# A change to a kernel

A Trainium2 kernel in raw Bass. Each change is traced through the code before it is run; then its result is given, and at the end why.

## The inputs

The reference program's inputs, by name, type and shape:

~~~text
L0_attn_x: float32 [32, 512, 256]
L0_attn_dn_g: float32 [256]
L0_attn_dn_b: float32 [256]
L0_attn_gates_w: float32 [256, 768]
L0_attn_gates_b: float32 [768]
L0_attn_lr_w: float32 [256, 1]
L0_attn_lr_b: float32 [1]
L0_attn_out_w: float32 [256, 256]
L0_attn_out_b: float32 [256]
L0_attn_mn_g: float32 [256]
L0_attn_mn_b: float32 [256]
L0_attn_w1: float32 [256, 256]
L0_attn_b1: float32 [256]
L0_attn_w2: float32 [256, 256]
L0_attn_b2: float32 [256]
L0_ffn_w_gate: int32 [768, 256]
L0_ffn_w_up: int32 [768, 256]
L0_ffn_w_down: int32 [256, 768]
~~~

## The kernel

This version passes the check below. Parts that the changes do not touch are left out, as marked.

~~~python
from contextlib import ExitStack
import concourse.bass as bass
from concourse import mybir
ALU = mybir.AluOpType
ACT = mybir.ActivationFunctionType
F32 = mybir.dt.float32
F32R = mybir.dt.float32r
I32 = mybir.dt.int32
P = 128
EPS = 1e-5
QUANT = 1.0 / 127.0
SUB = 32
A0, A1, A2, S0, FG, FU, FO0, FO1 = range(8)
def wait(eng, sem, value):
    if isinstance(value, int) and value <= 0:
        return
    eng.wait_ge(sem, value)
def delta_block_kernel(nc, x, dn_g, dn_b, gates_w, gates_b, lr_w, lr_b, out_w, out_b, mn_g, mn_b,
                       w1, b1, w2, b2, w_gate, w_up, w_down, out):
    NS, T, C = x.shape
    H = w_gate.shape[0]
    TB, CB, HB = T // P, C // P, H // P
# ... lines 23 to 26 left out
    S_S, S_B, S_R1, S_SH, S_LR = range(5)
# ... lines 28 to 30 left out
    QPB = P // SUB
    assert TB == 4 and CB == 2 and NS % GROUP == 0 and NS >= 3
    xhT_d = nc.dram_tensor("xhT_scratch", [NS, P, 2 * CB * T], F32, kind="Internal").ap()
# ... lines 34 to 37 left out
    x_v = x.rearrange("n (j p) c -> n p j c", p=P)
# ... lines 39 to 46 left out
    with ExitStack() as ctx:
# ... lines 48 to 50 left out
        def sem(name):
            held.append(nc.alloc_semaphore(name=name))
            return held[-1]
# ... lines 54 to 59 left out
        ps = ctx.enter_context(nc.psum_tensor("ps", [P, 8, 512], F32))
# ... lines 61 to 78 left out
        xt = sb("xt", [P, TB, C])
        xh = sb("xh", [P, TB, C])
        xhT = sb("xhT", [P, 2, CB, T], F32R)
# ... lines 82 to 85 left out
        scal = sb("scal", [P, NS, 5, TB])
# ... lines 87 to 109 left out
        def split_matmul(pe, dst, a2, a_at, b2, b_at, start, stop, before=None, **kw):
# ... lines 111 to 119 left out
        ones = sb("ones", [P, P])
        def invert_start(eng, lanes, m):
            eng.memset(lanes[1][:, :], 0.0).then_inc(lanes[4], 1)
        def invert_step(eng, lanes, m, q):
# ... lines 124 to 127 left out
            if q == 0:
                eng.wait_ge(zeroed_, m + 1)
                eng.wait_ge(low_in, 16 * (m + 1))
                eng.reciprocal(inv_diag, low[:, 0:SUB * SUB:SUB + 1]).then_inc(dinv, 1)
                return
            if q == 1:
                eng.wait_ge(dinv, m + 1)
                eng.tensor_tensor(low3, low3, inv_diag.unsqueeze(2).broadcast_to([P, SUB, SUB]), ALU.mult).then_inc(scaled_, 1)
# ... lines 136 to 139 left out
            if half == 0:
                if j == 0:
                    eng.wait_ge(scaled_, m + 1)
                wait(eng, subd, m * (SUB - 1) + j)
                eng.tensor_tensor(t3, low3[:, j + 1:SUB, j:j + 1].broadcast_to([P, n, w]),
                                  inv3[:, j:j + 1, 0:w].broadcast_to([P, n, w]), ALU.mult).then_inc(prod, 1)
            else:
                eng.wait_ge(prod, m * (SUB - 1) + j + 1)
                eng.tensor_tensor(inv3[:, j + 1:SUB, 0:w], inv3[:, j + 1:SUB, 0:w], t3,
                                  ALU.subtract).then_inc(subd, 1)
        def invert_flip(eng, lanes, m, done):
            low, inv, subd = lanes[0], lanes[1], lanes[-1]
            eng.wait_ge(subd, (SUB - 1) * (m + 1))
            eng.tensor_copy(low[:, :].rearrange("p (r c) -> p r c", c=SUB),
                            inv[:, :].rearrange("p (r c) -> p c r", c=SUB)).then_inc(done, 1)
        def lane_sems(tag):
            return tuple(sem(what + tag) for what in ("low_in", "inv_zero", "dinv", "low_scaled", "prod", "subd"))
        def load_diag(sp, n, done):
            diag = bass.AP(tensor=gg_d.tensor, offset=gg_d[n].offset + OFF, ap=[[GW + 1, P], [P, TB], [1, 1]])
            with nc.allow_non_contiguous_dma(reason="one diagonal"):
                sp.dma_start(dg[:, :].unsqueeze(2), diag).then_inc(done, 16)
        def key_scales(pool, n, loaded_, n_loaded, made, count):
# ... lines 162 to 166 left out
            pool.tensor_tensor(r, dg[:, :], ri, ALU.mult).then_inc(made[1], 1)
            pool.tensor_tensor(l_, scal[:, n, S_LR, :], ri, ALU.mult)
# ... lines 169 to 174 stand in the diff
        gates_v = gates_w.rearrange("(k p) o -> p k o", p=P)
        def col(v):
# ... lines 177 to 180 left out
        with ExitStack() as pre:
            KW = C + 2
            wall = sb("wallk", [P, CB, KW], c=pre)
            brow = sb("browk", [1, 2], c=pre)
            diff = sb("diff", [P, CB], c=pre)
            diff_bc = sb("diff_bc", [P, CB, P], c=pre)
# ... lines 187 to 198 left out
            ones_set, zeroed, minus = sem("ones_set"), sem("zeroed"), sem("minus")
            diff_done, diff_bc_done = sem("diff_done"), sem("diff_bc_done")
            wg_done, kcol_ps, kcol_done = sem("wg_done"), sem("kcol_ps"), sem("kcol_done")
# ... lines 202 to 206 left out
            T0, P0, G0 = 0, 2, 4
            def setup_sp(sp):
                load_x(sp, 0)
                with nc.allow_non_contiguous_dma(reason="a few columns, once"):
                    sp.dma_start(wall[:, :, 0:C], gates_v[:, :, C:2 * C]).then_inc(loaded, 16)
# ... lines 212 to 215 left out
                    sp.dma_start(wall[:, :, C:C + 1], lr_w.rearrange("(k p) o -> p k o", p=P)).then_inc(loaded, 16)
                    sp.dma_start(brow[:, 0:1], row(lr_b)).then_inc(loaded, 16)
            def setup_pool(pool):
                pool.memset(wall[:, :, C:KW], 0.0).then_inc(pads, 1)
                pool.memset(brow[:, :], 0.0).then_inc(pads, 1)
                pool.memset(ones[:, :], 1.0).then_inc(ones_set, 1)
# ... lines 222 to 226 left out
                for a in range(QPB - 1):
                    pool.memset(upper[a * SUB:(a + 1) * SUB, (a + 1) * SUB:P], -1.0).then_inc(minus, 1)
                pool.wait_ge(minus, QPB - 1)
# ... lines 230 to 236 left out
                pool.wait_ge(id_done, 1)
            def setup_dve(dve):
# ... lines 239 to 259 stand in the diff
                                             in1=lrow[:, :], op0=ALU.mult, op1=ALU.add).then_inc(wlr_done, 1)
                dve.wait_ge(wlr_done, CB)
                for q in range(2):
                    dve.tensor_copy(pT0[q][:, :, 0:2], wlr[:, :, :]).then_inc(lr0_done, 1)
                for q in range(2):
                    dve.tensor_copy(pT2[q][0][:, :, 0:2], wlr[:, :, :]).then_inc(lr_hi, 1)
                dve.wait_ge(lr_hi, 2)
                for q in range(2):
                    dve.tensor_tensor(pT2[q][1][:, :, 0:2], wlr[:, :, :], pT2[q][0][:, :, 0:2].bitcast(F32),
                                      ALU.subtract).then_inc(lr_lo, 1)
            def s_bank():
                return ps[:, G0 + 1, :].rearrange("p (k c) -> p k c", c=C)
# ... lines 272 to 274 left out
            def setup_act(act):
                act.wait_ge(ones_set, 1)
                act.activation(spare[:, :], ones[:, 0:TB], ACT.Identity)
                act.wait_ge(wkT_ps, 1)
                act.wait_ge(kcol_done, 1)
                for o in range(CB):
                    act.activation(wkT[:, o, :], ps[:, G0, o * C:(o + 1) * C], ACT.Identity, scale=1.0,
# ... lines 282 to 285 left out
            def setup_pe(pe):
                pe.wait_ge(ones_set, 1)
                keep_busy(pe, G0 + 3, 14)
# ... lines 289 to 306 stand in the diff
                pe.matmul(ps[:, P0 + 1, 0:2], ones[0:1, :], brow[:, :], start=False, stop=True).then_inc(lrow_ps, 1)
                pe.wait_ge(wkT_ev, CB)
                for m in range(CB):
                    for o in range(CB):
                        mm = pe.matmul(ps[:, G0 + 1, m * C:(m + 1) * C], wkT[:, o, m * P:(m + 1) * P], wkT[:, o, :],
                                       start=(o == 0), stop=(o == CB - 1))
                mm.then_inc(s_ps, 1)
            xk = sb("xk", [P, 3, TB, C], c=pre)
# ... lines 315 to 318 left out
            xhTk2 = [(t[:, 0, :, :], t[:, 1, :, :]) for t in xhTk]
            xhT0 = [sb(f"xhT0{q}", [P, CB, P], c=pre) for q in range(3)]
# ... lines 321 to 327 stand in the diff
            g_ps, g_act, g_dve = sem("g_ps"), sem("g_act"), sem("g_dve")
            def load_x(sp, n):
                sp.dma_start(xk[:, n % 3, :, :], x_v[n]).then_inc(x_in[n % 3], 16)
            def store_xhT(sp, n):
                for k in range(CB):
                    sp.wait_ge(xhT_lo[k], n + 1)
                sp.dma_start(xhT_d[n], xhTk[n % 3][:, :, :, :].bitcast(F32).rearrange("p h k t -> p (h k t)")).then_inc(xhT_out[n % 3], 16)
            def store_gram(sp, n):
# ... lines 336 to 338 left out
                for a in range(QPB):
                    sp.dma_start(low_v[n][a], ggk[n % 2][a * SUB:(a + 1) * SUB, OFF:GW].rearrange("p (j c) -> p j c", c=P)
                                 [:, :, a * SUB:(a + 1) * SUB]).then_inc(low_out[n % 2], 16)
                sp.dma_start(gg_d[n], ggk[n % 2]).then_inc(gg_out[n % 2], 16)
# ... lines 343 to 356 stand in the diff
                    if n < INTS_FIRST:
                        load_weights(sp, n)
# ... lines 359 to 361 left out
                        load_low(sp)
                    if n == INV_LAST + 1:
# ... lines 364 to 369 stand in the diff
                for j in range(TB):
                    bn = dve.bn_stats(bst[:, 0, j, :], xk[:, n % 3, j, :])
# ... lines 372 to 377 left out
                agg.then_inc(mv_done, 1)
            def dve_xhT(dve, n):
                for k in range(CB):
# ... lines 381 to 388 stand in the diff
            grams = ps[:, G0:G0 + TB, :]
            def blocks(n):
                return ggk[n % 2].rearrange("p (j c) -> p j c", c=P)
            def stored(eng, n):
                wait(eng, gg_out[n % 2], 16 * (n // 2))
                wait(eng, low_out[n % 2], 16 * QPB * (n // 2))
            def act_g(act, n):
# ... lines 396 to 399 left out
                act.activation(scal[:, n, S_LR, 2:4].unsqueeze(2), grams[:, 2:4, 0:1], ACT.Copy).then_inc(g_act, 1)
            def dve_g(dve, n):
# ... lines 402 to 407 left out
                dve.tensor_copy(scal[:, n, S_LR, 0:2].unsqueeze(2), grams[:, 0:2, 0:1]).then_inc(g_dve, 1)
            def keys_dve(dve):
# ... lines 410 to 426 stand in the diff
                    if n == INV_FIRST - 1:
                        for q in range(2):
# ... lines 429 to 431 left out
            def act_xhT(act, n):
                wait(act, xhT_out[n % 3], 16 * (n // 3))
                for k in range(CB):
# ... lines 435 to 450 stand in the diff
            def keys_act(act):
                make_xh(act, 0)
                act_s(act)
                act_xhT(act, 0)
                make_xh(act, 1)
# ... lines 456 to 464 stand in the diff
                act_g(act, NS - 2)
                act_g(act, NS - 1)
            def norms(pool, n):
                m, v = mv[:, n % 2, :, 0], mv[:, n % 2, :, 1]
                L = [lns[:, q, :] for q in range(4)]
                s_, b_, r1, sh = (scal[:, n, q, :] for q in (S_S, S_B, S_R1, S_SH))
                pool.wait_ge(mv_done, n + 1)
                pool.tensor_scalar(L[0], v, 1.0 + EPS, EPS * EPS, ALU.mult, ALU.add).then_inc(lstep[0], 1)
# ... lines 473 to 475 left out
                pool.tensor_tensor(L[1], s_, m, ALU.mult).then_inc(lstep[2], 1)
                pool.wait_ge(lstep[2], n + 1)
                pool.tensor_scalar(b_, L[1], -1.0, 1.0, ALU.mult, ALU.add).then_inc(ln_done, 1)
                pool.tensor_scalar(L[2], v, EPS, None, ALU.add).then_inc(lstep[3], 1)
# ... lines 480 to 482 left out
                pool.tensor_tensor(L[3], m, r1, ALU.mult).then_inc(lstep[5], 1)
                pool.wait_ge(lstep[5], n + 1)
                pool.tensor_scalar(sh, L[3], -1.0, None, ALU.mult).then_inc(ln_rest, 1)
            def keys_pool(pool):
                for n in range(3):
                    norms(pool, n)
                for n in range(NS):
# ... lines 490 to 492 left out
                    if n == INV_FIRST - 2:
                        invert_start(pool, lanes0, 0)
                    for q in range(2 + INV_EACH * (n - INV_FIRST), 2 + INV_EACH * (n - INV_FIRST + 1)):
                        if 2 <= q < INV_STEPS:
                            invert_step(pool, lanes0, 0, q)
                        elif q == INV_STEPS:
# ... lines 499 to 505 stand in the diff
                for k in range(CB):
                    for j in range(TB):
                        mm = pe.transpose(ps[:, T0 + k, j * P:(j + 1) * P], xh[:, j, k * P:(k + 1) * P], ident[:, :])
                    mm.then_inc(xhT_ps[k], 1)
            def pe_pT(pe, n):
                for m in range(CB):
                    wait(pe, pT_lo[m], n)
                    split_matmul(pe, ps[:, P0 + m, :], s2, [(slice(None), k, slice(m * P, (m + 1) * P)) for k in range(CB)],
                                 xhTk2[n % 3], [(slice(None), k, slice(None)) for k in range(CB)], True, True,
                                 before=None if m else lambda k: pe.wait_ge(xhT_lo[k], n + 1)).then_inc(pT_ps[m], 1)
            def pe_gram(pe, n):
                wait(pe, g_act, n)
                wait(pe, g_dve, n)
# ... lines 519 to 526 left out
                for k in range(CB):
                    pe.matmul(ps[:, G0, 0:2 + P], xhT0[n % 3][:, k, :], pT0[n % 2][:, k, :], start=(k == 0), stop=(k == CB - 1))
                row(3, 0, 2 + P, 2 + C, C).then_inc(g_ps, 1)
            def keys_pe(pe):
                pe_xhT(pe, 0)
                pe.wait_ge(s_lo, 1)
                for n in range(NS):
# ... lines 534 to 537 left out
                        pe.wait_ge(lr_lo, 2)
                        pe.wait_ge(lr0_done, 2)
# ... lines 540 to 555 stand in the diff
            qcol = sb("qcol", [P, QV // P], c=pre)
            mcol = sb("mcol", [P, 3, CB], c=pre)
            wo = sb("wo", [P, CB, C], c=pre)
            w1raw = sb("w1raw", [P, CB, C], c=pre)
            borow = sb("borow", [P, C], c=pre)
            wscaled = sb("wscaled", [P, CB, QV], c=pre)
# ... lines 562 to 570 left out
            w_shift_ps, w_shift_done, bqv_done = sem("w_shift_ps"), sem("w_shift_done"), sem("bqv_done")
            tq_ps, tq_done, vo_ps, vo_done = sem("tq_ps"), sem("tq_done"), sem("vo_ps"), sem("vo_done")
            qk_ps, qk_done = sem("qk_ps"), sem("qk_done")
            b1_ps, b1_sb, b1_done, w1_done, bo_done = sem("b1_ps"), sem("b1_sb"), sem("b1_done"), sem("w1_done"), sem("bo_done")
# ... lines 575 to 579 left out
            def piece(q):
                return ps[:, T0 + 1, q * P:(q + 1) * P]
# ... lines 582 to 587 left out
            def store_inv(sp):
                sp.wait_ge(flipped0, 1)
                sp.dma_start(inv_slot[0], lanes0[1][:, :]).then_inc(inv_out, 16)
                sp.dma_start(invT_slot[0], lanes0[0][:, :]).then_inc(inv_out, 16)
# ... lines 592 to 615 left out
                sp.dma_start(dst, src).then_inc(ints_in, 16)
            def load_first(sp):
# ... lines 618 to 626 stand in the diff
                    for a in range(QPB):
                        sp.dma_start(t[a * SUB:(a + 1) * SUB, :, a * SUB:(a + 1) * SUB], v[0][a]).then_inc(first_in, 16)
            def finish_sp(sp):
                for q in range(3):
                    sp.wait_ge(xhT_out[q], 16 * ((NS + 2 - q) // 3))
                sp.wait_ge(w_loaded, LOADS * 16)
                sp.wait_ge(ints_in, 16 * (INTS + 1))
                sp.wait_ge(first_in, 16 * FIRST)
                store_gram(sp, NS - 2)
# ... lines 636 to 642 stand in the diff
                if floats <= q < floats + 3:
                    dst, src = ((wgf, wgi), (wuf, wui), (wdf, wdi))[q - floats]
# ... lines 645 to 651 left out
            def prep_pool(pool, q):
                if q == 2:
                    pool.wait_ge(b1_sb, 1)
                    pool.tensor_tensor(b1f[:, :], b1w[:, :], mcol[:, 2, :], ALU.add).then_inc(b1_done, 1)
            def prep_act(act, q):
                if q == -1:
                    act.wait_ge(w_loaded, LOADS * 16)
                    for k in range(CB):
                        act.activation(wscaled[:, k, :], wqv[:, k, :], ACT.Identity, scale=dcol[:, 0, k:k + 1],
# ... lines 661 to 663 left out
                    act.activation(bo_bc[:, :], borow[:, :], ACT.Copy, scale=1.0 / C).then_inc(bo_done, 1)
                if q == 1:
# ... lines 666 to 672 stand in the diff
                    act.wait_ge(tq_ps, q - 1)
                    for o in range(CB):
                        op = act.activation((wqT, wvT)[q - 2][:, o, :], ps[:, T0 + 1, o * C:(o + 1) * C], ACT.Identity, scale=1.0,
# ... lines 676 to 688 left out
            def prep_evicted(pe, q):
                if 0 <= q < SPLIT_AT:
                    done, count = ((w_shift_done, 1), (b1_sb, 1), (tq_done, 1), (tq_done, 2), (vo_done, 1), (qk_done, 1))[q]
                    pe.wait_ge(done, count)
            def prep_pe(pe, q):
                if 0 <= q < SPLIT_AT:
# ... lines 695 to 711 stand in the diff
                        for k in range(CB):
                            c0 = (q - 2) * C + m * P
                            mm = pe.transpose(piece(CB * m + k), wscaled[:, k, c0:c0 + P], ident[:, :])
                    mm.then_inc(tq_ps, 1)
                if q == 4:
                    pe.wait_ge(tq_done, 2)
                    for m in range(CB):
                        for h in range(2):
                            for k in range(CB):
                                mm = pe.matmul(piece(2 * m + h), wvT[:, k, m * P:(m + 1) * P], wo[:, k, h * P:(h + 1) * P],
# ... lines 722 to 756 left out
        with ExitStack() as mc:
# ... lines 758 to 767 left out
            m2 = mb("m2", [P, CB, C])
            m22 = pair("m2", [P, CB, C], c=mc)
# ... lines 770 to 780 left out
            lanes = (mb("low", [P, SUB * SUB]), mb("inv", [P, SUB * SUB]), mb("tmp", [P, SUB // 2 * SUB // 2])) + lane_sems("")
            inv_out = sem("inv_out")
            INV_EACH = 10
            assert INV_EACH * (GROUP - 1) > INV_STEPS and SLOTS >= 3
            inv_in, gg_in, xhT_in, dg_in, xin, out_st = sem("inv_in"), sem("gg_in"), sem("xhT_in"), sem("dg_in"), sem("xin"), sem("out_st")
# ... lines 786 to 793 left out
            m2_ps, m2_sum, m2_hi, m2_ev = sem("m2_ps"), sem("m2_sum"), sem("m2_hi"), sem("m2_ev")
# ... lines 795 to 829 left out
            with nc.Block() as block:
# ... lines 831 to 949 left out
                def pe_body(pe, i, att, mlp, down, m, r):
# ... lines 951 to 1067 left out
                    if i == 0:
                        keep_busy(pe, S0, 6)
# ... lines 1070 to 1074 left out
                    if i == 0:
                        keep_busy(pe, S0, 9)
                    if mlp:
                        pe_gate_up(pe, i, 2)
# ... lines 1079 to 1085 stand in the diff
                        pe_gate_up(pe, i, 4)
                        pe_gate_up(pe, i, 5)
# ... lines 1088 to 1105 left out
                def act_hi(act, dst, banks, src, done, n):
                    for k in range(CB):
                        act.wait_ge(src[k], n)
                        act.activation(dst[:, k, :], ps[:, banks[k], :], ACT.Copy).then_inc(done[k], 1)
                def act_relu(act, i, m, dst, done):
# ... lines 1111 to 1114 left out
                    act.activation(dst[:, m, :], ps[:, (FU, S0)[m], :], ACT.Relu, bias=b1f[:, m:m + 1]).then_inc(done[m], 1)
# ... lines 1116 to 1121 left out
                def act_body(act, i, att, mlp, down, m, r):
# ... lines 1123 to 1136 left out
                    if att:
                        wait(act, xin, i * 16)
                        wait(act, rho_made[2], i)
# ... lines 1140 to 1218 left out
                def masked(dve, i):
                    dve.wait_ge(pT_ps, i + 1)
                    dve.tensor_tensor(p1[0:REST, :, SUB:P], levels(A0, REST, slice(0, REST)),
                                      upper[0:REST, SUB:P].unsqueeze(1).broadcast_to([REST, TB, REST]), ALU.mult).then_inc(pT_ev, 1)
                def row_block(dve, i, f):
                    src_ps, done = ((xa_ps, xa_ev), (xb_ps, xb_ev), (x128_ps, x128_ev))[f - 1]
                    dve.wait_ge(src_ps, TB * (i + 1))
                    rows = slice(f * SUB, (f + 1) * SUB)
                    for j in range(TB):
                        op = dve.tensor_copy(xinv[rows, j, 0:f * SUB], ps[j * SUB:(j + 1) * SUB, row_bank(f), 0:f * SUB])
                    op.then_inc(done, 1)
# ... lines 1230 to 1238 left out
                def dve_eps(dve, n_done, mv_, mvd, ls, done):
                    dve.wait_ge(mvd, n_done)
                    dve.tensor_scalar(ls[:, 0, :], mv_[:, :, 1], EPS, None, ALU.add).then_inc(done, 1)
                def dve_x2(dve, i, half, *rows):
# ... lines 1243 to 1246 left out
                    for j in rows or (2 * half, 2 * half + 1):
                        dve.scalar_tensor_tensor(out=x2s[i % 2][:, j, :], in0=xa2[:, j, :], scalar=scal[:, i - 1, S_SH, j:j + 1],
                                                 in1=ps[:, FO0 + half, (j % 2) * C:(j % 2 + 1) * C],
                                                 op0=ALU.add, op1=ALU.add).then_inc(x2_ev[j], 1)
# ... lines 1251 to 1259 left out
                def dve_up(dve, i, h):
# ... lines 1261 to 1267 left out
                    dve.tensor_tensor(hf[:, h % 2, :], ps[:, up_bank(h), :], sg[:, h % 2, :], ALU.mult).then_inc(hf_ev[h], 1)
                def dve_rest(dve, lo, whole, hi, hi_done, n_done, done):
                    dve.wait_ge(hi_done, n_done)
                    dve.tensor_tensor(lo, whole, hi.bitcast(F32), ALU.subtract).then_inc(done, 1)
# ... lines 1272 to 1281 left out
                def dve_out(dve, i, half):
# ... lines 1283 to 1285 left out
                    if i <= NS:
                        down = ps[:, (FG, FU)[half], :].rearrange("p (j c) -> p j c", c=C)
                    else:
                        down = ps[:, (A0, FO0)[half]:(A0, FO0)[half] + 2, 0:C]
                    dve.scalar_tensor_tensor(
                        out=ot[:, 2 * half:2 * half + 2, :], in0=down, scalar=QUANT * QUANT,
                        in1=x2s[(i - 1) % 2][:, 2 * half:2 * half + 2, :],
                        op0=ALU.mult, op1=ALU.add).then_inc(ot_ev[half], 1)
                def bank3(bank):
                    return ps[:, bank, :].rearrange("p (k c) -> p k c", c=C)
                def dve_invert(dve, m, r, first, end):
                    if r is not None:
                        for q in range(INV_EACH * r + first, min(INV_EACH * r + end, INV_STEPS + 1)):
                            if q < INV_STEPS:
                                invert_step(dve, lanes, m, q)
# ... lines 1301 to 1320 stand in the diff
                        if down:
                            row_block(dve, i, 2)
                        if i == 0:
                            row_block(dve, i, 3)
                        wait(dve, gg_in, i * 16)
                        after(dve, w_ps[0], i)
                        dve.tensor_copy(gl2[0][:, :], gg[:, 0:OFF]).then_inc(gl_hi, 1)
                        if i > 0:
                            row_block(dve, i, 3)
# ... lines 1330 to 1357 left out
                    if mlp:
                        dve.wait_ge(ln3_done, i)
                        after(dve, xh3_rest, i - 1)
                        dve.scalar_tensor_tensor(out=sc3[:, 1, :], in0=mv3[:, :, 0], scalar=-1.0, in1=sc3[:, 0, :],
                                                 op0=ALU.mult, op1=ALU.mult).then_inc(ln3_shift, 1)
# ... lines 1363 to 1376 left out
                    if att:
                        dve_rest(dve, bt2[1][:, :, :], bank3(A2), bt2[0][:, :, :], bt_hi, i + 1, bt_ev)
# ... lines 1379 to 1382 left out
                    if att:
                        dve_rest(dve, e2[1][:, :, :], bank3(A0), e2[0][:, :, :], e_hi, i + 1, e_ev)
# ... lines 1385 to 1388 left out
                    if att:
                        dve.wait_ge(m2_ps, i + 1)
                        dve.tensor_tensor(m2[:, :, :], bank3(A1), bo_bc[:, :].unsqueeze(1).broadcast_to([P, CB, C]),
# ... lines 1392 to 1400 stand in the diff
                    if att:
                        wait(dve, xin, i * 16)
# ... lines 1403 to 1405 left out
                        for j in range(TB):
                            if j % 2 == 0:
                                dve.wait_ge(y_ps[j // 2], i + 1)
                            dve.scalar_tensor_tensor(out=a0[:, j, :], in0=xt[:, j, :], scalar=scal[:, i, S_R1, j:j + 1],
                                                     in1=ps[:, (A0, A2)[j // 2], (j % 2) * C:(j % 2 + 1) * C],
                                                     op0=ALU.mult, op1=ALU.add).then_inc(a0_ev[j], 1)
# ... lines 1412 to 1416 left out
                        dve.tensor_scalar(ls2[:, 1, :], mv2[:, :, 0], -1.0, None, ALU.mult).then_inc(l2[1], 1)
# ... lines 1418 to 1426 left out
                def pool_rstd(pool, n_done, ls, eps_done, sc, done):
                    pool.wait_ge(eps_done, n_done)
                    pool.tensor_tensor(sc[:, 0, :], ls[:, 0, :], mhalf4[:, :], ALU.pow).then_inc(done, 1)
                def pool_body(pool, i, att, mlp, down, m, r):
                    if i == 1:
                        pool.wait_ge(wt_ps, FFN_STEPS)
                    if mlp:
# ... lines 1434 to 1436 left out
                        pool.tensor_tensor(sc2[:, 1, :], sc2[:, 0, :], ls2[:, 1, :], ALU.mult).then_inc(ln2_done, 1)
                        for k in range(CB):
                            after(pool, t3_ps[k], i - 1)
# ... lines 1440 to 1448 stand in the diff
                        if not att:
                            for k in range(CB):
                                pool.wait_ge(t2_ev[k], i)
# ... lines 1452 to 1457 stand in the diff
                                           ALU.subtract).then_inc(gl_lo, 1)
                    if att:
# ... lines 1460 to 1462 left out
                        pool.tensor_tensor(xhm2[1][:, :, :], xh[:, :, :], xhm2[0][:, :, :].bitcast(F32),
# ... lines 1464 to 1466 left out
                    if att:
                        wait(pool, xin, i * 16)
# ... lines 1469 to 1471 left out
                        pool.tensor_tensor(xa[:, :, :], xt[:, :, :], b2_bc[:, :].unsqueeze(1).broadcast_to([P, TB, C]),
                                           ALU.add).then_inc(xb_done, 1)
# ... lines 1474 to 1485 left out
                def load_inv(sp, n, dst, src):
                    for a in range(QPB):
                        sp.dma_start(dst[a * SUB:(a + 1) * SUB, :, a * SUB:(a + 1) * SUB], src[n][a]).then_inc(inv_in, 16)
                def load_blocks(sp, n):
                    sp.wait_ge(pT_ps, n)
                    wait(sp, inv_out, 32 * (n // GROUP))
# ... lines 1492 to 1496 left out
                    grams_stored(sp, n + 1)
# ... lines 1498 to 1509 stand in the diff
                    sp.dma_start(out_v[n], ot[:, :, :]).then_inc(out_st, 16)
                def next_slot(sp, m, more):
                    sp.wait_ge(flipped, m + 1)
                    sp.dma_start(inv_slot[m + 1], lanes[1][:, :]).then_inc(inv_out, 16)
                    sp.dma_start(invT_slot[m + 1], lanes[0][:, :]).then_inc(inv_out, 16)
                    if more:
                        sp.wait_ge(inv_out, 32 * (m + 1))
                        lows_stored(sp, GROUP * (m + 3))
                        sp.dma_start(lanes[0][:, :], low_slot[m + 2]).then_inc(lanes[3], 16)
# ... lines 1519 to 1524 left out
                def _(sp):
# ... lines 1526 to 1531 stand in the diff
                        sp_body(sp, n)
                    for n in range(NS - 3, NS - 1):
# ... lines 1534 to 1557 left out
~~~

## The check

Each version is built for the chip and then run in the instruction-level simulator with its race detector on. The run must end, and the outputs must be finite and agree with the reference within bounds. A version can fail by a data race, a semaphore race, a deadlock, NaN or inf, wrong values, a read of memory that it has not written, or a refusal by the build. The simulator fills memory that was never written with NaN and refuses most reads of bytes that still belong to an earlier tile.

## Change 1, to the kernel above

~~~diff
--- before.py
+++ after.py
@@ -169,6 +169,14 @@
             pool.wait_ge(made[1], count)
             pool.tensor_tensor(s_, scal[:, n, S_S, :], r, ALU.mult)
             pool.tensor_tensor(b_, scal[:, n, S_B, :], r, ALU.mult).then_inc(made[2], 1)
+        def column_products(pe, n, out_col, weights, column, done):
+            for o in range(n):
+                for k in range(CB):
+                    for g in range(QPB):
+                        mm = pe.matmul(out_col(o)[g * SUB:(g + 1) * SUB, :], weights(o, k, g), column[:, k:k + 1],
+                                       start=(k == 0), stop=(k == CB - 1))
+                        if o == n - 1 and k == CB - 1:
+                            mm.then_inc(done, 1)
         def keep_busy(pe, bank, count):
             for _ in range(count):
                 pe.matmul(ps[:, bank, 0:P], ones[:, :], ones[:, :], start=True, stop=True)
@@ -239,21 +247,22 @@
                 dve.wait_ge(ones_set, 1)
                 dve.wait_ge(loaded, 6 * 16)
                 dve.tensor_tensor(diff[:, :], dcol[:, 1, :], dcol[:, 0, :], ALU.subtract).then_inc(diff_done, 1)
-                dve.wait_ge(diff_done, 1)
-                for k in range(CB):
-                    dve.tensor_scalar(diff_bc[:, k, :], ones[:, :], diff[:, k:k + 1], None,
-                                      ALU.mult).then_inc(diff_bc_done, 1)
                 for k in range(CB):
                     dve.tensor_scalar(wg[:, k, :], wall[:, k, 0:C], dcol[:, 0, k:k + 1], None, ALU.mult).then_inc(wg_done, 1)
                 dve.tensor_scalar(kbias[:, 1, :], kbias[:, 0, :], 1.0 / C, None, ALU.mult).then_inc(kbias_done, 1)
             def setup_kcol(dve):
                 dve.wait_ge(kbias_done, 1)
-                dve.wait_ge(kcol_ps, 1)
+                dve.wait_ge(kcol_ps, QPB)
                 dve.scalar_tensor_tensor(out=kcol[:, :], in0=ps[:, P0, 0:CB], scalar=1.0 / C, in1=kbias[:, 1, :],
                                          op0=ALU.mult, op1=ALU.add).then_inc(kcol_done, 1)
-            def setup_lr(dve):
+                dve.wait_ge(diff_done, 1)
+                for k in range(CB):
+                    dve.tensor_scalar(diff_bc[:, k, :], ones[:, :], diff[:, k:k + 1], None,
+                                      ALU.mult).then_inc(diff_bc_done, 1)
+            def setup_lrow(dve):
                 dve.wait_ge(lrow_ps, 1)
                 dve.tensor_scalar(lrow[:, :], ps[:, P0 + 1, 0:2], 1.0 / C, None, ALU.mult).then_inc(lrow_done, 1)
+            def setup_lr(dve):
                 dve.wait_ge(lrow_done, 1)
                 for k in range(CB):
                     dve.scalar_tensor_tensor(out=wlr[:, k, :], in0=wall[:, k, C:KW], scalar=dcol[:, 0, k:k + 1],
@@ -289,18 +298,14 @@
                 pe.wait_ge(loaded, 6 * 16)
                 pe.wait_ge(ones_set, 1)
                 pe.wait_ge(diff_done, 1)
-                for o in range(CB):
-                    for k in range(CB):
-                        mm = pe.matmul(ps[:, P0, o:o + 1], wall[:, k, o * P:(o + 1) * P], diff[:, k:k + 1],
-                                       start=(k == 0), stop=(k == CB - 1))
-                mm.then_inc(kcol_ps, 1)
+                column_products(pe, CB, lambda o: ps[:, P0, o:o + 1],
+                                lambda o, k, g: wall[:, k, o * P + g * SUB:o * P + (g + 1) * SUB], diff, kcol_ps)
                 pe.wait_ge(id_done, 1)
                 pe.wait_ge(wg_done, CB)
                 for o in range(CB):
                     for k in range(CB):
                         mm = pe.transpose(ps[:, G0, o * C + k * P:o * C + (k + 1) * P], wg[:, k, o * P:(o + 1) * P], ident[:, :])
                 mm.then_inc(wkT_ps, 1)
-                keep_busy(pe, G0 + 3, 6)
                 pe.wait_ge(diff_bc_done, CB)
                 for k in range(CB):
                     pe.matmul(ps[:, P0 + 1, 0:2], diff_bc[:, k, :], wall[:, k, C:KW], start=(k == 0), stop=False)
@@ -321,7 +326,7 @@
             lr0_done = sem("lr0_done")
             x_in, xhT_out = sems("x_in", 3), sems("xhT_out", 3)
             bn_done, bn_copied = sem("bn_done"), sem("bn_copied")
-            mv_done, ln_done, xh_done = sem("mv_done"), sem("ln_done"), sem("xh_done")
+            mv_done, ln_done, xh_done, xh_first = sem("mv_done"), sem("ln_done"), sem("xh_done"), sem("xh_first")
             lstep, ln_rest = sems("lstep", 6), sem("ln_rest")
             xhT_ps, xhT_hi, xhT_lo = sems("xhT_ps", CB), sems("xhT_hi", CB), sems("xhT_lo", CB)
             pT_ps, pT_hi, pT_lo = sems("pT_ps", CB), sems("pT_hi", CB), sems("pT_lo", CB)
@@ -343,14 +348,14 @@
             def keys_sp(sp):
                 for n in range(1, 3):
                     load_x(sp, n)
-                sp.wait_ge(xh_done, 1)
+                xh_made(sp, 0)
                 load_x(sp, 3)
                 store_xhT(sp, 0)
                 for n in range(NS):
                     if n >= 2:
                         store_gram(sp, n - 2)
                     if n + 4 < NS:
-                        sp.wait_ge(xh_done, n + 2)
+                        xh_made(sp, n + 1)
                         load_x(sp, n + 4)
                     if n + 1 < NS:
                         store_xhT(sp, n + 1)
@@ -364,6 +369,8 @@
                         store_inv(sp)
                     if n == INV_LAST + 2:
                         load_first(sp)
+                    if n == NS - 2:
+                        sp.dma_start(xt[:, :, :], x_v[0]).then_inc(first_in, 16)
             def stats(dve, n):
                 dve.wait_ge(x_in[n % 3], 16 * (n // 3 + 1))
                 wait(dve, ln_rest, n - 1)
@@ -381,8 +388,8 @@
                     dve.wait_ge(xhT_hi[k], n + 1)
                     dve.tensor_tensor(xhTk2[n % 3][1][:, k, :], ps[:, T0 + k, :], xhTk2[n % 3][0][:, k, :].bitcast(F32),
                                       ALU.subtract).then_inc(xhT_lo[k], 1)
-            def dve_pT(dve, n):
-                for k in range(CB):
+            def dve_pT(dve, n, which=range(CB)):
+                for k in which:
                     dve.wait_ge(pT_hi[k], n + 1)
                     dve.tensor_tensor(pT2[n % 2][1][:, k, 2:2 + T], ps[:, P0 + k, :], pT2[n % 2][0][:, k, 2:2 + T].bitcast(F32),
                                       ALU.subtract).then_inc(pT_lo[k], 1)
@@ -410,17 +417,25 @@
                 stats(dve, 0)
                 setup_dve(dve)
                 setup_kcol(dve)
+                dve_xh(dve, 0)
                 stats(dve, 1)
-                setup_lr(dve)
+                setup_lrow(dve)
                 setup_s(dve)
                 dve_xhT(dve, 0)
+                dve_xh(dve, 1)
+                setup_lr(dve)
                 stats(dve, 2)
                 for n in range(NS):
                     if n >= 2:
                         dve_g(dve, n - 2)
-                    dve_pT(dve, n)
-                    if n + 1 < NS:
-                        dve_xhT(dve, n + 1)
+                    if n == 0:
+                        dve_pT(dve, 0, range(1))
+                        dve_xhT(dve, 1)
+                        dve_pT(dve, 0, range(1, CB))
+                    else:
+                        dve_pT(dve, n)
+                        if n + 1 < NS:
+                            dve_xhT(dve, n + 1)
                     if n + 3 < NS:
                         stats(dve, n + 3)
                     prep_dve(dve, n - PREP)
@@ -435,16 +450,28 @@
                     act.wait_ge(xhT_ps[k], n + 1)
                     act.activation(xhTk2[n % 3][0][:, k, :], ps[:, T0 + k, :], ACT.Copy)
                     act.activation(xhT0[n % 3][:, k, :], ps[:, T0 + k, 0:P], ACT.Copy).then_inc(xhT_hi[k], 1)
-            def act_pT(act, n):
-                for k in range(CB):
+            def act_pT(act, n, which=range(CB)):
+                for k in which:
                     act.wait_ge(pT_ps[k], n + 1)
                     act.activation(pT2[n % 2][0][:, k, 2:2 + T], ps[:, P0 + k, :], ACT.Copy)
                     act.activation(pT0[n % 2][:, k, 2:2 + P], ps[:, P0 + k, 0:P], ACT.Copy).then_inc(pT_hi[k], 1)
+            SHARED = 2
+            def xh_made(eng, n):
+                eng.wait_ge(xh_done, n + 1)
+                eng.wait_ge(xh_first, min(n + 1, SHARED))
+            def dve_xh(dve, n):
+                dve.wait_ge(ln_done, n + 1)
+                for k in range(CB):
+                    wait(dve, xhT_ps[k], n)
+                for j in range(2):
+                    op = dve.tensor_scalar(xh[:, j, :], xk[:, n % 3, j, :], scal[:, n, S_S, j:j + 1], scal[:, n, S_B, j:j + 1],
+                                           ALU.mult, ALU.add)
+                op.then_inc(xh_first, 1)
             def make_xh(act, n):
                 act.wait_ge(ln_done, n + 1)
                 for k in range(CB):
                     wait(act, xhT_ps[k], n)
-                for j in range(TB):
+                for j in range(2 if n < SHARED else 0, TB):
                     op = act.activation(xh[:, j, :], xk[:, n % 3, j, :], ACT.Identity,
                                         scale=scal[:, n, S_S, j:j + 1], bias=scal[:, n, S_B, j:j + 1])
                 op.then_inc(xh_done, 1)
@@ -456,9 +483,14 @@
                 for n in range(NS):
                     if n >= 2:
                         act_g(act, n - 2)
-                    act_pT(act, n)
-                    if n + 1 < NS:
-                        act_xhT(act, n + 1)
+                    if n == 0:
+                        act_pT(act, 0, range(1))
+                        act_xhT(act, 1)
+                        act_pT(act, 0, range(1, CB))
+                    else:
+                        act_pT(act, n)
+                        if n + 1 < NS:
+                            act_xhT(act, n + 1)
                     if n + 2 < NS:
                         make_xh(act, n + 2)
                     prep_act(act, n - PREP)
@@ -499,7 +531,7 @@
                             invert_flip(pool, lanes0, 0, flipped0)
                 key_scales(pool, 0, first_in, 16 * FIRST, first_rho, 1)
             def pe_xhT(pe, n):
-                pe.wait_ge(xh_done, n + 1)
+                xh_made(pe, n)
                 for k in range(CB):
                     wait(pe, xhT_lo[k], n)
                 prep_evicted(pe, n - 2 - PREP)
@@ -540,16 +572,17 @@
                     if n >= 1:
                         pe_gram(pe, n - 1)
                     prep_pe(pe, n - PREP)
+                keep_busy(pe, P0, 4)
                 pe_gram(pe, NS - 1)
                 keep_busy(pe, P0, 5)
             lanes0 = (sb("low0", [P, SUB * SUB], c=pre), sb("inv0", [P, SUB * SUB], c=pre),
                       sb("tmp0", [P, SUB // 2 * SUB // 2], c=pre)) + lane_sems("_first")
             inv_out, first_in, first_rho = sem("inv_out_first"), sem("first_in"), sems("first_rho", 3)
-            FIRST = 2 * QPB + 4
+            FIRST = 2 * QPB + 3
             INV_FIRST, INV_EACH = GROUP + 4, 4
             INV_LAST = INV_FIRST + (INV_STEPS - 2) // INV_EACH
             flipped0 = sem("flipped_first")
-            assert INV_LAST + 2 < NS
+            assert INV_LAST + 2 < NS - 1
             QV = 2 * C
             wqv = sb("wqv", [P, CB, QV], c=pre)
             bqv = sb("bqv", [P, 2, QV // P], c=pre)
@@ -618,9 +651,6 @@
                 sp.wait_ge(gg_out[0], 16)
                 sp.dma_start(gg[:, :], gg_d[0]).then_inc(first_in, 16)
                 load_diag(sp, 0, first_in)
-                sp.wait_ge(xhT_out[0], 16)
-                sp.dma_start(xhT[:, :, :, :].bitcast(F32).rearrange("p h k t -> p (h k t)"), xhT_d[0]).then_inc(first_in, 16)
-                sp.dma_start(xt[:, :, :], x_v[0]).then_inc(first_in, 16)
                 sp.wait_ge(inv_out, 32)
                 sp.wait_ge(x32_zero, 2)
                 for t, v in ((xinv, inv_v), (xT32, invT_v)):
@@ -636,7 +666,7 @@
             def prep_dve(dve, q):
                 if q == 0:
                     dve.wait_ge(bqv_done, 1)
-                    dve.wait_ge(w_shift_ps, 1)
+                    dve.wait_ge(w_shift_ps, QPB)
                     dve.scalar_tensor_tensor(out=qcol[:, :], in0=ps[:, T0 + 1, 0:QV // P], scalar=1.0 / C, in1=bqv[:, 1, :],
                                              op0=ALU.mult, op1=ALU.add).then_inc(w_shift_done, 1)
                 floats = INTS_FIRST + INTS + 1 - PREP
@@ -666,7 +696,7 @@
                     for k in range(CB):
                         act.activation(w1f[:, k, :], w1raw[:, k, :], ACT.Identity, scale=mcol[:, 0, k:k + 1],
                                        bias=zero4[:, 0:1]).then_inc(w1_done, 1)
-                    act.wait_ge(b1_ps, 1)
+                    act.wait_ge(b1_ps, QPB)
                     act.activation(b1w[:, :], piece(0)[:, 0:CB], ACT.Copy).then_inc(b1_sb, 1)
                 if q in (2, 3):
                     act.wait_ge(w_shift_done, 1)
@@ -695,17 +725,11 @@
                     pe.wait_ge(xhT_lo[1], q + PREP + 2)
                 if q == 0:
                     pe.wait_ge(w_loaded, LOADS * 16)
-                    for b in range(4):
-                        for k in range(CB):
-                            mm = pe.matmul(ps[:, T0 + 1, b:b + 1], wqv[:, k, b * P:(b + 1) * P], diff[:, k:k + 1],
-                                           start=(k == 0), stop=(k == CB - 1))
-                    mm.then_inc(w_shift_ps, 1)
+                    column_products(pe, QV // P, lambda b: ps[:, T0 + 1, b:b + 1],
+                                    lambda b, k, g: wqv[:, k, b * P + g * SUB:b * P + (g + 1) * SUB], diff, w_shift_ps)
                 if q == 1:
-                    for m in range(CB):
-                        for k in range(CB):
-                            mm = pe.matmul(piece(0)[:, m:m + 1], w1raw[:, k, m * P:(m + 1) * P], mcol[:, 1, k:k + 1],
-                                           start=(k == 0), stop=(k == CB - 1))
-                    mm.then_inc(b1_ps, 1)
+                    column_products(pe, CB, lambda m: piece(0)[:, m:m + 1],
+                                    lambda m, k, g: w1raw[:, k, m * P + g * SUB:m * P + (g + 1) * SUB], mcol[:, 1, :], b1_ps)
                 if q in (2, 3):
                     pe.wait_ge(scaled, CB)
                     for m in range(CB):
@@ -1079,7 +1103,7 @@
                         pe_gate_up(pe, i, 3)
                     if att:
                         pe.wait_ge(m2_ev, i + 1)
-                        wait(pe, xhT_in, 16 * i)
+                        pe.wait_ge(xhT_in, 16 * (i + 1))
                         pe_tokens(pe, A0, 0, xhT2, m22, y_ps[0])
                         pe_tokens(pe, A2, 1, xhT2, m22, y_ps[1])
                     if mlp:
@@ -1301,20 +1325,21 @@
                             else:
                                 invert_flip(dve, lanes, m, flipped)
                 def dve_body(dve, i, att, mlp, down, m, r):
+                    if att and not down:
+                        masked(dve, i)
+                        row_block(dve, i, 1)
                     if mlp:
                         dve.wait_ge(l2[2], i)
                         for k in range(CB):
                             after(dve, t3_ps[k], i - 1)
                         dve.tensor_scalar(xn[:, 1, :], a0[:, 1, :], mv2[:, 1, 0:1], sc2[:, 0, 1:2],
                                           ALU.subtract, ALU.mult).then_inc(xh2_first, 1)
-                    if att:
+                    if att and down:
                         masked(dve, i)
                     if down:
                         dve_hl(dve, i - 1, HB - 1)
                     if att:
-                        row_block(dve, i, 1)
-                        if not down:
-                            row_block(dve, i, 2)
+                        row_block(dve, i, 1 if down else 2)
                     if mlp:
                         dve_lo(dve, xh2T2[1], xh2T2[0], (FO0, FO1), t2_hi, t2_ev, i)
                     if att:
@@ -1392,9 +1417,9 @@
                                           ALU.add).then_inc(m2_sum, 1)
                     if mlp:
                         dve_up(dve, i, 2)
+                    if att:
+                        dve_rest(dve, m22[1][:, :, :], m2[:, :, :], m22[0][:, :, :], m2_hi, i + 1, m2_ev)
                     dve_invert(dve, m, r, 8, 9)
-                    if att:
-                        dve_rest(dve, m22[1][:, :, :], m2[:, :, :], m22[0][:, :, :], m2_hi, i + 1, m2_ev)
                     if mlp:
                         dve_up(dve, i, 3)
                     dve_invert(dve, m, r, 9, INV_EACH)
@@ -1440,9 +1465,6 @@
                         pool.wait_ge(ln2_done, i)
                         pool.tensor_scalar(xn[:, 0, :], a0[:, 0, :], sc2[:, 0, 0:1], sc2[:, 1, 0:1],
                                            ALU.mult, ALU.add).then_inc(xh2_done, 1)
-                    if r == 0:
-                        wait(pool, inv_out, 32 * m)
-                        invert_start(pool, lanes, m)
                     if mlp:
                         for j in range(TB):
                             after(pool, x2_ev[j], i - 1)
@@ -1452,6 +1474,9 @@
                         pool.wait_ge(xb_done, i)
                         after(pool, hl_ev[HB - 1], i - 1)
                         pool.tensor_tensor(xa2[:, :, :], xa[:, :, :], a0[:, :, :], ALU.add).then_inc(xa_done, 1)
+                    if r == 0:
+                        wait(pool, inv_out, 32 * m)
+                        invert_start(pool, lanes, m)
                     if att:
                         pool.wait_ge(gl_hi, i + 1)
                         pool.tensor_tensor(gl2[1][:, :], gg[:, 0:OFF], gl2[0][:, :].bitcast(F32),
@@ -1498,12 +1523,14 @@
                     sp.dma_start(gg[:, :], gg_d[n]).then_inc(gg_in, 16)
                     sp.wait_ge(z_ps[0], n)
                     load_inv(sp, n, xinv, inv_v)
+                def load_xhT(sp, n):
+                    sp.dma_start(xhT[:, :, :, :].bitcast(F32).rearrange("p h k t -> p (h k t)"), xhT_d[n]).then_inc(xhT_in, 16)
                 def load_rows(sp, n):
                     sp.wait_ge(a0_ev[TB - 1], n)
                     sp.wait_ge(xb_done, n)
                     sp.dma_start(xt[:, :, :], x_v[n]).then_inc(xin, 16)
                     sp.wait_ge(y_ps[1], n)
-                    sp.dma_start(xhT[:, :, :, :].bitcast(F32).rearrange("p h k t -> p (h k t)"), xhT_d[n]).then_inc(xhT_in, 16)
+                    load_xhT(sp, n)
                 def store_out(sp, n):
                     sp.wait_ge(ot_ev[0], n + 1)
                     sp.wait_ge(ot_ev[1], n + 1)
@@ -1526,6 +1553,7 @@
                     lows_stored(sp, GROUP * 2)
                     sp.dma_start(lanes[0][:, :], low_slot[1]).then_inc(lanes[3], 16)
                     store_gram(sp, NS - 1)
+                    load_xhT(sp, 0)
                     for n in range(1, NS):
                         if n % GROUP == 0:
                             next_slot(sp, n // GROUP - 1, n // GROUP < SLOTS - 1)
~~~

### Trace

1. The hunks, in order.
 - (a) Adds `column_products`: 32-column matmuls into quadrant slices, with QPB increments of `done`.
 - (b) Moves `diff_bc` into `setup_kcol`, waits `kcol_ps` for QPB, and splits `setup_lrow` from `setup_lr`.
 - (c) `setup_pe` uses (a) in bank P0 and drops `keep_busy(pe, G0 + 3, 6)`.
 - (d) Adds semaphore `xh_first`, `xh_made`, `dve_xh` and `SHARED = 2`; `make_xh` halves its rows for n < 2.
 - (e) `keys_sp` waits through `xh_made` and loads `xt` at n == NS - 2.
 - (f) `dve_pT` and `act_pT` gain `which`; iteration 0 interleaves `xhT(1)` between the two halves.
 - (g) `keys_pe` gains `keep_busy(pe, P0, 4)` before `pe_gram(pe, NS - 1)`.
 - (h) `FIRST` drops by one, an assert tightens, and `load_first` loses the `xhT` and `xt` loads.
 - (i) `prep_pe` uses (a), with waits of QPB on `w_shift_ps` and `b1_ps`.
 - (j) PE waits `xhT_in` for 16*(i+1); `load_xhT` is split out and called for 0.
 - (k) The main DVE body moves `masked` and `row_block`, and the `m22` remainder; Pool moves `invert_start`.

2. `column_products`. QPB = 128 // 32 = 4. For o = 0, k = 0 starts groups in quadrants g = 0..3, and k = 1 accumulates in each. Can one `start` clear another open group? The Trainium skill's PSUM page says the clear covers the bank times the quadrants written, so the four open groups are independent. When o = 1 starts, the groups of o = 0 are closed. The last o and k = 1 give 4 increments, and the consumers wait for `QPB`, so all four are needed. Outputs start at partitions 0, 32, 64 and 96 with 32 rows, which are legal column tiles. `mcol[:, 1, :]` sliced `[:, k:k + 1]` is the old `mcol[:, 1, k:k + 1]`. Closed.

3. Setup order. Does `diff_bc` after `kcol` make a cycle? PE issues the kcol products after `diff_done`, then the transposes after `wg_done`, and only then waits `diff_bc_done`. DVE has posted `diff_done` and `wg_done` before it waits `kcol_ps`, and it retains `dve.wait_ge(diff_done, 1)` before reading `diff`. No cycle. The removed busy matmuls posted no semaphore.

4. `setup_lr` moved later. `wlr` reads `lrow` behind `dve.wait_ge(lrow_done, 1)`. Its writes are columns 0:2 of `pT0` and `pT2`; ACT writes from column 2 up, so the bytes are disjoint. PE still waits `lr_lo` 2 and `lr0_done` 2. The preceding `dve_xh(dve, 1)` needs `ln_done` 2 (after `stats(1)`) and `xhT_ps` 1 (from `pe_xhT(0)`), neither of which needs `setup_lr`. Closed.

5. `xh` halves. DVE writes rows j = 0, 1 and ACT j = 2, 3, for n = 0 and 1. `dve_xh` waits `ln_done` n+1 before reading `scal`, and `xhT_ps[k]` n before overwriting `xh`. PE waits `xh_done` n+1 and `xh_first` min(n+1, 2); DVE increments `xh_first` exactly twice. SP reuses `xk` slot 0 after `xh_made(sp, 0)` and slot (n+1)%3 after `xh_made(sp, n + 1)`. Closed.

6. Iteration 0. ACT does pT half 0, xhT(1), pT half 1, and DVE the same. `pe_pT(0)` has `wait(pe, pT_lo[m], 0)`, which is no wait. `pe_xhT(1)` needs `xh_done` 2, `xh_first` 2 and `xhT_lo` 1, all before either eviction of pT(0). Whichever of the two PE issues first, neither engine starves. `make_xh(2)` comes after and waits `xhT_ps` 2.

7. `first_in` count. Remaining increments: `gg` 1, the diagonal 1, `xt` 1, and the two `QPB` loops 8, which makes 11. `FIRST = 2 * 4 + 3` = 11. The `xt` load sits in `keys_sp`, before `finish_sp` waits. The assert: `INV_STEPS` is about 64 from the step numbering, and a GROUP of 8 fits the lanes, so `INV_LAST + 2` is 29. The old assert with NS % 8 == 0 gives NS >= 32, and 29 < 31 holds.

8. `xhT`. `load_xhT(sp, 0)` follows `finish_sp`'s waits on every `xhT_out`, so `xhT_d[0]` has landed. PE waits 16 at i = 0. Load n waits `y_ps[1]` n, whose matmuls had waited for 16*n. One load is in flight at a time. Closed for the printed reader; other readers of `xhT`, if any, are not printed.

9. `keep_busy(pe, P0, 4)`. It writes `ps[:, P0, 0:P]`, bank 2, columns 0:128, with `start=True`, and has no wait. Who still uses bank P0? `pe_pT(NS - 1)` wrote `ps[:, P0 + 0, :]`. ACT reads it in `act_pT(NS - 1)`, twice (`pT2` hi and `pT0`), and DVE reads it in `dve_pT(NS - 1)` before raising `pT_lo[0]` to NS. The old `keep_busy(pe, P0, 5)` stood after `pe_gram(NS - 1)`, which consumes `pT0` and both halves of `pT2` and so must follow those evictions.

10. Does anything before the new call wait for them? The last trip, n = NS - 1, runs `pe_gram(pe, NS - 2)`, whose printed waits are `g_act` NS - 2 and `g_dve` NS - 2. Those are met by `act_g(NS - 3)` and `dve_g(NS - 3)`, which ACT and DVE issue at the head of their trip n = NS - 1, ahead of `act_pT(NS - 1)` and `dve_pT(NS - 1)`. The operands of that gram are pT(NS - 2), covered by `pT_lo` NS - 1, which `pe_pT(NS - 1)` already waited for. So `pT_lo[0]` = NS is demanded by none of these.

11. Could `prep_pe(pe, NS - 1 - PREP)` close it? Its printed wait `pe.wait_ge(xhT_lo[1], q + PREP + 2)` would need NS + 1 at that trip, which never comes, so that branch belongs to early q. The rest of `prep_pe` is left out. A printed line that orders P0's readers before the write does not exist. PE reaches the four matmuls soon after the gram, while ACT and DVE may still be reading bank 2. The Trainium skill's PSUM page says a TensorE write beside a ScalarE or VectorE read of one bank and quadrant is a collision, and it would also replace pT data by 128.0.

12. Remaining places. The `m22` remainder only passes one inversion step. `invert_start` now follows waits of step i - 1, and DVE's use waits `zeroed_`. `masked` and `row_block(1)` ahead of the `xn` write at an i with mlp but no down wait on `pT_ps` and `xa_ps`; PE's order there is left out, so a cycle cannot be shown.

13. Weighing. The added busy matmuls into P0 before the last gram have no ordering against the reads of pT(NS - 1). That is a race, met before any output comparison. The forecast is a data race on PSUM bank P0; the remaining doubt is the unseen end of `prep_pe`.

Verdict before the run: it fails with a data race (chance of passing: 20 in 100).

### Result

The version failed with a data race.

~~~text
PsumBankConflict: PSUM bank conflict (core 0): PE WRITE(ps) and the earlier DVE READ(ps) both use PSUM bank 2, partitions 0-31, and nothing orders them: the earlier instruction is DVE instruction #566 and engine PE is only synchronized with DVE instructions through #565.
Prior Instruction I-2089 : DVE TensorTensor wait:S[pT_hi0]>=32 out=[dt.float32r@pT1_set+1030:[[2056, 128], [1, 512]]] in=[dt.float32@ps_set+1024:[[4096, 128], [1, 512]], dt.float32@pT1_set+2:[[2056, 128], [1, 512]]] op=AluOpType.subtract  update:S[pT_lo0]++1
Current Instruction I-4928 :  PE Matmult out=[dt.float32@ps_set+1024:[[4096, 128], [1, 128]]] in=[dt.float32@ones_set:[[128, 128], [1, 128]], dt.float32@ones_set:[[128, 128], [1, 128]]] start_tensor_calc=True stop_tensor_calc=True tile_size=(128, 128) tile_position=(0, 0) 
~~~

## Trying a fix

Steps 9 to 11 found this: PE's matmul I-4928 is `keep_busy(pe, P0, 4)` in bank 2, unordered after DVE read I-2089 of `dve_pT(NS - 1)`, which waits `pT_hi0` 32. A repair needs a bank already drained, so the matmuls can still fill the gap.

~~~diff
--- before.py
+++ after.py
@@ -573,5 +573,5 @@
                         pe_gram(pe, n - 1)
                     prep_pe(pe, n - PREP)
-                keep_busy(pe, P0, 4)
+                keep_busy(pe, T0, 4)
                 pe_gram(pe, NS - 1)
                 keep_busy(pe, P0, 5)
~~~

Bank T0 last held `xhT(NS - 1)`. PE waited for `xhT_lo[0]` to reach NS inside `pe_pT(NS - 1)`, and that count follows the ACT and DVE reads. Printed prep work uses bank T0 + 1 only, and later A0 groups are written by PE itself. The risks are a left-out prep use of T0 and the reordered `masked` and `row_block` in the main body, whose PE order is not printed. Neither outweighs the closed ordering. Chance of passing: 82 in 100.

The patched version passed the check.

The run confirms that the race is gone and that no second fault shows in the simulator; the patched version was not run on a chip. The patch cures the fault: the four filler matmuls stay where the change put them, without a new wait, and write a bank whose reads PE has already waited for. The left-out prep use that the forecast feared met no complaint, though those lines of `prep_pe` are not printed. Nothing is given up.

## Why change 1 failed

Filler matmuls are PSUM writes like any others, so the readers of their bank must be finished or on other quadrants. Before the change, P0 was filled only after the last gram. That gram's printed waits ask for 31 on `g_act` and `g_dve`, which `act_g(29)` and `dve_g(29)` do not reach; they are met by work queued after the last pT evictions. For ACT that is the printed `act_g(act, NS - 2)`; DVE's matching call stands in left-out lines, but the printed loop calls `dve_g` only up to 29.

The rule comes from the message and from the Trainium skill's PSUM page: a TensorE write and a VectorE read overlapping in one bank and quadrant collide. If they overlap on a chip (not run), the read mostly returns wrong data; an earlier write would also replace unread data with 128.0.

The trace in hindsight. The forecast was right. Steps 9 to 11 decided it, and they hold. Step 7 rests on unprinted `INV_STEPS` and `GROUP`, though the message's count of 32 agrees with its NS. Step 8 leaves possible unseen readers of `xhT`, step 11 an unseen part of `prep_pe`, and step 12 an unseen PE order. The message settles step 11's doubt, since PE was synchronized only through #565. The possible cycle of step 12 stands in the patched version too, which ran to its end in the simulator. The message names only the DVE pair, not ACT's reads of the bank.

To carry over. When filler matmuls are added ahead of a wait that used to protect them, find the last evictions of the bank they write and the semaphore PE has already waited on that covers those reads; a wait inside the following gram comes too late.
